# A change to a kernel

A Trainium2 kernel in Tile for eight cores. Each change is traced through the code before it is run; then its result is given, and at the end why.

## The inputs

From the reference program:

~~~python
kernel_name = 'mk_adj_preln_d1_adj_512_d36d89'
def setup_float32(seed: int = 0):
    np.random.seed(seed)
    _w = jnp.asarray
    def _rec_inputs():
        import jax
        import jax.numpy as jnp
        _gk = jax.random.key(0)
        x = -0.0002928 + 1 * jax.random.normal(jax.random.fold_in(_gk, 1), (16, 1024, 512), jnp.float32)
        _w = (1.0 + jnp.arange(1024, dtype=jnp.float32)) ** -0.5
        _w = _w / _w.mean()
        _pij = jnp.clip(0.00390625 * _w[:, None] * _w[None, :], 0.0, 1.0)
        _a = jax.random.uniform(jax.random.fold_in(_gk, 2), (1024, 1024)) < _pij
        _a = jnp.logical_or(_a, jnp.eye(1024, dtype=bool))
        _af = _a.astype(jnp.float32)
        adj = _af
        return x, adj
    x, adj = _rec_inputs()
    def _L0_gnn_setup():
        import jax, jax.numpy as jnp
        import numpy as np
        B, N, D = (4, 2048, 512)
        H, HD = (8, 64)
        key = jax.random.key(0)
        ks = jax.random.split(key, 6)
        x = jax.random.normal(ks[0], (B, N, D), dtype=jnp.float32)
        adj = (jax.random.uniform(ks[1], (N, N)) < 0.1).astype(jnp.float32)
        adj = jnp.maximum(adj, jnp.eye(N, dtype=jnp.float32))
        s = 0.02
        Wq = jax.random.normal(ks[2], (D, H * HD), dtype=jnp.float32) * s
        Wk = jax.random.normal(ks[3], (D, H * HD), dtype=jnp.float32) * s
        Wv = jax.random.normal(ks[4], (D, H * HD), dtype=jnp.float32) * s
        bq = jnp.zeros((H * HD,), dtype=jnp.float32)
        bk = jnp.zeros((H * HD,), dtype=jnp.float32)
        bv = jnp.zeros((H * HD,), dtype=jnp.float32)
        return {'x': x, 'adj': adj, 'Wq': Wq, 'bq': bq, 'Wk': Wk, 'bk': bk, 'Wv': Wv, 'bv': bv}
    _L0_gnn_all = _L0_gnn_setup()
    _L0_gnn_in = {k: v for k, v in _L0_gnn_all.items() if k in ('Wq', 'bq', 'Wk', 'bk', 'Wv', 'bv', )}
    del _L0_gnn_all
    return {
        "x": x,
        "adj": adj,
        "L0_gnn_Wq": _L0_gnn_in["Wq"],
        "L0_gnn_bq": _L0_gnn_in["bq"],
        "L0_gnn_Wk": _L0_gnn_in["Wk"],
        "L0_gnn_bk": _L0_gnn_in["bk"],
        "L0_gnn_Wv": _L0_gnn_in["Wv"],
        "L0_gnn_bv": _L0_gnn_in["bv"],
    }
def setup_inputs():
    return {k: jnp.asarray(v).astype(jnp.bfloat16) for k, v in setup_float32(0).items()}
~~~

## The kernel

This version passes the check below.

~~~python
import concourse.bass as bass
from concourse import mybir
BF = mybir.dt.bfloat16
F32 = mybir.dt.float32
ALU = mybir.AluOpType
ACT = mybir.ActivationFunctionType
GROUPS = [list(range(8))]
B, N, D, H, HD = 2, 1024, 512, 8, 64
def input_shard_spec():
    return {"x": (("core_a", "core_b", "hbm"), None, None)}
def kernel(tc, ins, outs):
    nc = tc.nc
    out = outs[0]
    x, adj = ins["x"], ins["adj"]
    from contextlib import ExitStack
    with ExitStack() as st:
        const = st.enter_context(tc.tile_pool(name="const", bufs=1))
        xp = st.enter_context(tc.tile_pool(name="xp", bufs=1))
        hp = st.enter_context(tc.tile_pool(name="hp", bufs=3))
        small = st.enter_context(tc.tile_pool(name="small", bufs=4))
        big = st.enter_context(tc.tile_pool(name="big", bufs=1))
        pt = st.enter_context(tc.tile_pool(name="pt", bufs=4))
        op = st.enter_context(tc.tile_pool(name="op", bufs=2))
        ev = st.enter_context(tc.tile_pool(name="ev", bufs=1))
        ps_s = st.enter_context(tc.tile_pool(name="ps_s", bufs=2, space=bass.MemoryType.PSUM))
        ps_av = st.enter_context(tc.tile_pool(name="ps_av", bufs=2, space=bass.MemoryType.PSUM))
        ps_m = st.enter_context(tc.tile_pool(name="ps_m", bufs=2, space=bass.MemoryType.PSUM))
        nc.scalar.preload_act_table_set("natural_log_exp_and_others")
        ident = const.tile([128, 128], BF, name="ident")
        nc.gpsimd.memset(ident[:], 0.0)
        nc.gpsimd.affine_select(
            out=ident[:], in_=ident[:], compare_op=ALU.not_equal, fill=1.0, base=0,
            pattern=[[-1, 128]], channel_multiplier=1)
        xt = [[xp.tile([128, 4, D], BF, name=f"x{b}{h}") for h in range(2)] for b in range(B)]
        def load_x(b, h):
            nc.sync.dma_start(
                out=xt[b][h][:],
                in_=x[b, h * 512:(h + 1) * 512, :].rearrange("(t p) d -> p t d", p=128))
        w = {}
        for nm in ("q", "k"):
            w[nm, 0] = const.tile([128, 4, 128], BF, name=f"w{nm}0")
            w[nm, 1] = const.tile([128, 4, 384], BF, name=f"w{nm}1")
        w["v"] = const.tile([128, 4, D], BF, name="wv")
        adjn = [const.tile([128, 4, N], BF, name=f"adjn{h}") for h in range(2)]
        def wsrc(nm):
            return ins[f"L0_gnn_W{nm}"][:, :].rearrange("(k p) c -> p k c", p=128)
        def load_adj(h):
            nc.scalar.dma_start(
                out=adjn[h][:], in_=adj[h * 512:(h + 1) * 512, :].rearrange("(t p) j -> p t j", p=128))
        load_x(0, 0)
        nc.scalar.dma_start(out=w["q", 0][:], in_=wsrc("q")[:, :, 0:128])
        nc.scalar.dma_start(out=w["k", 0][:], in_=wsrc("k")[:, :, 0:128])
        load_adj(0)
        load_x(0, 1)
        nc.sync.dma_start(out=w["v"][:], in_=wsrc("v"))
        nc.sync.dma_start(out=w["q", 1][:], in_=wsrc("q")[:, :, 128:512])
        nc.sync.dma_start(out=w["k", 1][:], in_=wsrc("k")[:, :, 128:512])
        load_adj(1)
        load_x(1, 0)
        load_x(1, 1)
        bq = const.tile([128, 4], BF, name="bq")
        bk = const.tile([128, 4], BF, name="bk")
        bv = const.tile([128, D], BF, name="bv")
        with nc.allow_non_contiguous_dma(reason="bias columns"):
            nc.gpsimd.dma_start(out=bq[:], in_=ins["L0_gnn_bq"][:].rearrange("(k p) -> p k", p=128))
            nc.gpsimd.dma_start(out=bk[:], in_=ins["L0_gnn_bk"][:].rearrange("(k p) -> p k", p=128))
        nc.gpsimd.dma_start(out=bv[:], in_=ins["L0_gnn_bv"][:].unsqueeze(0).broadcast_to([128, D]))
        eps = const.tile([128, 1], F32, name="eps")
        nc.vector.memset(eps[:], 1e-5)
        hT = [big.tile([128, 4, N], BF, name=f"hT{b}") for b in range(B)]
        qT = [[big.tile([128, N], BF, name=f"qT{b}{p}") for p in range(4)] for b in range(B)]
        kT = [[big.tile([128, N], BF, name=f"kT{b}{p}") for p in range(4)] for b in range(B)]
        v = [[big.tile([128, H, HD + 1], BF, name=f"v{b}{j}") for j in range(8)] for b in range(B)]
        maskT = [[big.tile([128, 512], BF, name=f"m{h}{j}") for j in range(8)] for h in range(2)]
        rz = big.tile([128, 2, 2, 8, 4], F32, name="rz")
        for b in range(B):
            for j in range(8):
                nc.gpsimd.memset(v[b][j][:, :, HD:HD + 1], 1.0)
        def ln(b, h):
            stats = small.tile([128, 4, 6], F32, name="stats")
            mv = small.tile([128, 4, 2], F32, name="mv")
            rstd = small.tile([128, 4], F32, name="rstd")
            for t in range(4):
                nc.vector.bn_stats(stats[:, t, :], xt[b][h][:, t, :])
                nc.vector.bn_aggr(mv[:, t, :], stats[:, t, :])
            nc.scalar.activation(rstd[:], mv[:, :, 1], ACT.Ln, bias=eps[:])
            nc.scalar.activation(rstd[:], rstd[:], ACT.Exp, scale=-0.5)
            hn = hp.tile([128, 4, D], BF, name="hn")
            if b == 0:
                for t in range(4):
                    nc.vector.tensor_scalar(
                        hn[:, t, :], xt[b][h][:, t, :], mv[:, t, 0:1], rstd[:, t:t + 1],
                        op0=ALU.subtract, op1=ALU.mult)
            else:
                nm = small.tile([128, 4], F32, name="nm")
                nc.vector.tensor_scalar(nm[:], mv[:, :, 0], -1.0, None, op0=ALU.mult)
                for t in range(4):
                    nc.gpsimd.tensor_scalar(
                        hn[:, t, :], xt[b][h][:, t, :], nm[:, t:t + 1], rstd[:, t:t + 1],
                        op0=ALU.add, op1=ALU.mult)
            for t2 in range(2):
                tp = ps_m.tile([128, 4, 256], BF, name="tp", tag="m")
                for k in range(4):
                    for u in range(2):
                        nc.tensor.transpose(
                            tp[:, k, u * 128:(u + 1) * 128],
                            hn[:, t2 * 2 + u, k * 128:(k + 1) * 128], ident[:])
                c0 = h * 512 + t2 * 256
                nc.vector.tensor_scalar(hT[b][:, :, c0:c0 + 256], tp[:], 0.0, None, op0=ALU.max)
        def qk(b, p, h, nm):
            ps = ps_m.tile([128, 512], F32, name="qkps", tag="m")
            wt = w[nm, 0][:] if p == 0 else w[nm, 1][:, :, (p - 1) * 128:p * 128]
            for k in range(4):
                nc.tensor.matmul(ps[:], wt[:, k, :], hT[b][:, k, h * 512:(h + 1) * 512],
                                 start=(k == 0), stop=(k == 3))
            dst, bias = (qT, bq) if nm == "q" else (kT, bk)
            nc.vector.tensor_scalar(dst[b][p][:, h * 512:(h + 1) * 512], ps[:],
                                    bias[:, p:p + 1], None, op0=ALU.add)
        def vproj(b, j):
            ps = ps_m.tile([128, 512], F32, name="vps", tag="m")
            for k in range(4):
                nc.tensor.matmul(ps[:], hT[b][:, k, j * 128:(j + 1) * 128], w["v"][:, k, :],
                                 start=(k == 0), stop=(k == 3))
            nc.vector.tensor_copy(v[b][j][:, :, 0:HD], ps[:].rearrange("p (h d) -> p h d", h=H))
        def mask(h, j2):
            tp = ps_m.tile([128, 2, 4, 128], BF, name="mtp", tag="m")
            for u in range(2):
                for t in range(4):
                    nc.tensor.transpose(
                        tp[:, u, t, :], adjn[h][:, t, (j2 * 2 + u) * 128:(j2 * 2 + u + 1) * 128], ident[:])
            for u in range(2):
                nc.vector.tensor_scalar(
                    maskT[h][j2 * 2 + u][:], tp[:, u].rearrange("p t c -> p (t c)"), 0.0, None,
                    op0=ALU.not_equal)
        def attn(b, h, p, ot):
            av = [ps_av.tile([128, 4, HD + 1], F32, name="av", tag="av") for _ in range(2)]
            for j in range(8):
                s = ps_s.tile([128, 2, 512], F32, name="s")
                for u in range(2):
                    r = slice(64 * u, 64 * u + 64)
                    nc.tensor.matmul(s[:, u, :], kT[b][p][r, j * 128:(j + 1) * 128],
                                     qT[b][p][r, h * 512:(h + 1) * 512], start=True, stop=True)
                e = pt.tile([128, 2, 512], BF, name="e")
                nc.scalar.activation(e[:], s[:], ACT.Exp, scale=0.125)
                em = pt.tile([128, 2, 512], BF, name="em")
                nc.vector.tensor_tensor(
                    em[:], e[:], maskT[h][j][:].unsqueeze(1).broadcast_to([128, 2, 512]), op=ALU.mult)
                for u in range(2):
                    for t in range(4):
                        nc.tensor.matmul(
                            av[u][:, t, :], em[:, u, t * 128:(t + 1) * 128], v[b][j][:, 2 * p + u, :],
                            start=(j == 0 and t == 0), stop=(j == 7), skip_group_check=True)
            for u in range(2):
                hd = 2 * p + u
                r = rz[:, b, h, hd, :]
                nc.vector.reciprocal(r, av[u][:, :, HD])
                nc.vector.tensor_tensor(
                    ot[:, :, hd * HD:(hd + 1) * HD], av[u][:, :, 0:HD],
                    r.unsqueeze(2).broadcast_to([128, 4, HD]), op=ALU.mult)
        def send(b, h, ot):
            of = op.tile([128, 4, D], BF, name="of")
            for t in range(4):
                nc.gpsimd.tensor_tensor(of[:, t, :], ot[:, t, :], xt[b][h][:, t, :], op=ALU.add)
            every = ev.tile([128, 8, 4 * D], BF, name="every")
            with tc.collective(replica_groups=GROUPS, shared_outs=[every[:]], sems=1) as cc:
                (recv,) = cc.sems
                inc = cc.remote_dma_broadcast_einops(
                    every[:], of[:].rearrange("p t d -> p (t d)"), remote_sem=recv, repeat="R p f -> S p R f")
                cc.wait_inc(recv, inc, acquire=[every[:]])
            for r in range(8):
                nc.sync.dma_start(
                    out=out[2 * r + b, h * 512:(h + 1) * 512, :].rearrange("(t p) d -> p t d", p=128),
                    in_=every[:, r, :].rearrange("p (t d) -> p t d", t=4))
        def prep_first(b):
            ln(b, 0)
            qk(b, 0, 0, "k")
            qk(b, 0, 0, "q")
            ln(b, 1)
            qk(b, 0, 1, "k")
        def residual(b, h):
            for t in range(4):
                nc.gpsimd.tensor_tensor(xt[b][h][:, t, :], xt[b][h][:, t, :], bv[:], op=ALU.add)
        prep_first(0)
        for j2 in range(4):
            mask(0, j2)
        for j in range(8):
            vproj(0, j)
        for b in range(B):
            for h in range(2):
                ot = op.tile([128, 4, D], BF, name="ot")
                residual(b, h)
                for p in range(4):
                    attn(b, h, p, ot)
                    if h == 0:
                        qk(b, p, 1, "q")
                        if p < 3:
                            qk(b, p + 1, 0, "k")
                            qk(b, p + 1, 0, "q")
                            qk(b, p + 1, 1, "k")
                        if b == 0:
                            mask(1, p)
                    elif b == 0:
                        if p == 0:
                            ln(1, 0)
                            ln(1, 1)
                        if p == 1:
                            qk(1, 0, 0, "k")
                            qk(1, 0, 0, "q")
                            qk(1, 0, 1, "k")
                            for j in range(4):
                                vproj(1, j)
                        if p == 2:
                            for j in range(4, 8):
                                vproj(1, j)
                send(b, h, ot)
~~~

## The check

Each version is built for the chip and then run in the instruction-level simulator with its race detector on. The run must end, and the outputs must be finite and agree with the reference within bounds. A version can fail by a data race, a semaphore race, a deadlock, NaN or inf, wrong values, a read of memory that it has not written, or a refusal by the build. The simulator fills memory that was never written with NaN and refuses most reads of bytes that still belong to an earlier tile. Tile gives a tile its slot at its first write; tiles of one tag take their slots in the order in which the code first writes them, while other ready work may be reordered; a deadlock over slots is found when the kernel is built.

## Change 1, to the kernel above

~~~diff
--- before.py
+++ after.py
@@ -1,30 +1,33 @@
+from contextlib import ExitStack
 import concourse.bass as bass
 from concourse import mybir
 BF = mybir.dt.bfloat16
 F32 = mybir.dt.float32
 ALU = mybir.AluOpType
 ACT = mybir.ActivationFunctionType
+ENG = mybir.EngineType
 GROUPS = [list(range(8))]
 B, N, D, H, HD = 2, 1024, 512, 8, 64
+RUN = 3
 def input_shard_spec():
     return {"x": (("core_a", "core_b", "hbm"), None, None)}
 def kernel(tc, ins, outs):
     nc = tc.nc
     out = outs[0]
     x, adj = ins["x"], ins["adj"]
-    from contextlib import ExitStack
     with ExitStack() as st:
         const = st.enter_context(tc.tile_pool(name="const", bufs=1))
         xp = st.enter_context(tc.tile_pool(name="xp", bufs=1))
-        hp = st.enter_context(tc.tile_pool(name="hp", bufs=3))
+        hp = st.enter_context(tc.tile_pool(name="hp", bufs=4))
+        a8 = st.enter_context(tc.tile_pool(name="a8", bufs=3))
         small = st.enter_context(tc.tile_pool(name="small", bufs=4))
         big = st.enter_context(tc.tile_pool(name="big", bufs=1))
-        pt = st.enter_context(tc.tile_pool(name="pt", bufs=4))
-        op = st.enter_context(tc.tile_pool(name="op", bufs=2))
-        ev = st.enter_context(tc.tile_pool(name="ev", bufs=1))
-        ps_s = st.enter_context(tc.tile_pool(name="ps_s", bufs=2, space=bass.MemoryType.PSUM))
-        ps_av = st.enter_context(tc.tile_pool(name="ps_av", bufs=2, space=bass.MemoryType.PSUM))
-        ps_m = st.enter_context(tc.tile_pool(name="ps_m", bufs=2, space=bass.MemoryType.PSUM))
+        ep = st.enter_context(tc.tile_pool(name="ep", bufs=18))
+        op = st.enter_context(tc.tile_pool(name="op", bufs=3))
+        ev = st.enter_context(tc.tile_pool(name="ev", bufs=2))
+        ring = st.enter_context(tc.tile_pool(name="ring", bufs=4, space=bass.MemoryType.PSUM))
+        def slot(name, dt=F32):
+            return ring.tile([128, 1024 if dt == F32 else 2048], dt, name=name, tag="r")
         nc.scalar.preload_act_table_set("natural_log_exp_and_others")
         ident = const.tile([128, 128], BF, name="ident")
         nc.gpsimd.memset(ident[:], 0.0)
@@ -32,184 +35,262 @@
             out=ident[:], in_=ident[:], compare_op=ALU.not_equal, fill=1.0, base=0,
             pattern=[[-1, 128]], channel_multiplier=1)
         xt = [[xp.tile([128, 4, D], BF, name=f"x{b}{h}") for h in range(2)] for b in range(B)]
-        def load_x(b, h):
-            nc.sync.dma_start(
-                out=xt[b][h][:],
-                in_=x[b, h * 512:(h + 1) * 512, :].rearrange("(t p) d -> p t d", p=128))
+        def load_x(b, h, pieces):
+            src = x[b, h * 512:(h + 1) * 512, :].rearrange("(t p) d -> p t d", p=128)
+            n = 4 // pieces
+            for i in range(pieces):
+                nc.sync.dma_start(out=xt[b][h][:, i * n:(i + 1) * n, :], in_=src[:, i * n:(i + 1) * n, :])
         w = {}
         for nm in ("q", "k"):
             w[nm, 0] = const.tile([128, 4, 128], BF, name=f"w{nm}0")
             w[nm, 1] = const.tile([128, 4, 384], BF, name=f"w{nm}1")
         w["v"] = const.tile([128, 4, D], BF, name="wv")
-        adjn = [const.tile([128, 4, N], BF, name=f"adjn{h}") for h in range(2)]
+        adjn = [a8.tile([128, 4, N], BF, name=f"adjn{h}", tag="a") for h in range(2)]
         def wsrc(nm):
             return ins[f"L0_gnn_W{nm}"][:, :].rearrange("(k p) c -> p k c", p=128)
         def load_adj(h):
-            nc.scalar.dma_start(
+            nc.sync.dma_start(
                 out=adjn[h][:], in_=adj[h * 512:(h + 1) * 512, :].rearrange("(t p) j -> p t j", p=128))
-        load_x(0, 0)
-        nc.scalar.dma_start(out=w["q", 0][:], in_=wsrc("q")[:, :, 0:128])
-        nc.scalar.dma_start(out=w["k", 0][:], in_=wsrc("k")[:, :, 0:128])
-        load_adj(0)
-        load_x(0, 1)
-        nc.sync.dma_start(out=w["v"][:], in_=wsrc("v"))
-        nc.sync.dma_start(out=w["q", 1][:], in_=wsrc("q")[:, :, 128:512])
-        nc.sync.dma_start(out=w["k", 1][:], in_=wsrc("k")[:, :, 128:512])
-        load_adj(1)
-        load_x(1, 0)
-        load_x(1, 1)
         bq = const.tile([128, 4], BF, name="bq")
         bk = const.tile([128, 4], BF, name="bk")
         bv = const.tile([128, D], BF, name="bv")
+        load_x(0, 0, 2)
+        nc.sync.dma_start(out=w["k", 0][:], in_=wsrc("k")[:, :, 0:128])
+        nc.sync.dma_start(out=w["q", 0][:], in_=wsrc("q")[:, :, 0:128])
+        load_x(0, 1, 2)
+        load_adj(0)
+        load_adj(1)
+        nc.sync.dma_start(out=w["k", 1][:], in_=wsrc("k")[:, :, 128:512])
+        nc.sync.dma_start(out=w["q", 1][:], in_=wsrc("q")[:, :, 128:512])
+        nc.sync.dma_start(out=w["v"][:], in_=wsrc("v"))
+        load_x(1, 0, 1)
+        load_x(1, 1, 1)
         with nc.allow_non_contiguous_dma(reason="bias columns"):
             nc.gpsimd.dma_start(out=bq[:], in_=ins["L0_gnn_bq"][:].rearrange("(k p) -> p k", p=128))
             nc.gpsimd.dma_start(out=bk[:], in_=ins["L0_gnn_bk"][:].rearrange("(k p) -> p k", p=128))
         nc.gpsimd.dma_start(out=bv[:], in_=ins["L0_gnn_bv"][:].unsqueeze(0).broadcast_to([128, D]))
         eps = const.tile([128, 1], F32, name="eps")
         nc.vector.memset(eps[:], 1e-5)
-        hT = [big.tile([128, 4, N], BF, name=f"hT{b}") for b in range(B)]
+        hT = [a8.tile([128, 4, N], BF, name=f"hT{b}", tag="a") for b in range(B)]
         qT = [[big.tile([128, N], BF, name=f"qT{b}{p}") for p in range(4)] for b in range(B)]
         kT = [[big.tile([128, N], BF, name=f"kT{b}{p}") for p in range(4)] for b in range(B)]
-        v = [[big.tile([128, H, HD + 1], BF, name=f"v{b}{j}") for j in range(8)] for b in range(B)]
-        maskT = [[big.tile([128, 512], BF, name=f"m{h}{j}") for j in range(8)] for h in range(2)]
-        rz = big.tile([128, 2, 2, 8, 4], F32, name="rz")
+        v = [[big.tile([128, 2, H, HD + 1], BF, name=f"v{b}{j}") for j in range(4)] for b in range(B)]
+        maskT = [[big.tile([128, 2, 512], BF, name=f"m{h}{j}") for j in range(4)] for h in range(2)]
+        rz = big.tile([128, 2, 4, 2, 2, 4], F32, name="rz")
         for b in range(B):
-            for j in range(8):
-                nc.gpsimd.memset(v[b][j][:, :, HD:HD + 1], 1.0)
-        def ln(b, h):
-            stats = small.tile([128, 4, 6], F32, name="stats")
-            mv = small.tile([128, 4, 2], F32, name="mv")
-            rstd = small.tile([128, 4], F32, name="rstd")
-            for t in range(4):
-                nc.vector.bn_stats(stats[:, t, :], xt[b][h][:, t, :])
+            for j in range(4):
+                nc.gpsimd.memset(v[b][j][:, :, :, HD:HD + 1], 1.0)
+        hns = {}
+        def ln_part(b, h, g, on_act):
+            stats = small.tile([128, 2, 6], F32, name="stats")
+            mv = small.tile([128, 2, 2], F32, name="mv")
+            rstd = small.tile([128, 2], F32, name="rstd")
+            nm = small.tile([128, 2], F32, name="nm")
+            hn = hp.tile([128, 2, D], BF, name="hn")
+            for t in range(2):
+                nc.vector.bn_stats(stats[:, t, :], xt[b][h][:, 2 * g + t, :])
                 nc.vector.bn_aggr(mv[:, t, :], stats[:, t, :])
             nc.scalar.activation(rstd[:], mv[:, :, 1], ACT.Ln, bias=eps[:])
             nc.scalar.activation(rstd[:], rstd[:], ACT.Exp, scale=-0.5)
-            hn = hp.tile([128, 4, D], BF, name="hn")
-            if b == 0:
-                for t in range(4):
-                    nc.vector.tensor_scalar(
-                        hn[:, t, :], xt[b][h][:, t, :], mv[:, t, 0:1], rstd[:, t:t + 1],
-                        op0=ALU.subtract, op1=ALU.mult)
-            else:
-                nm = small.tile([128, 4], F32, name="nm")
+            if b == 1:
                 nc.vector.tensor_scalar(nm[:], mv[:, :, 0], -1.0, None, op0=ALU.mult)
-                for t in range(4):
-                    nc.gpsimd.tensor_scalar(
-                        hn[:, t, :], xt[b][h][:, t, :], nm[:, t:t + 1], rstd[:, t:t + 1],
-                        op0=ALU.add, op1=ALU.mult)
-            for t2 in range(2):
-                tp = ps_m.tile([128, 4, 256], BF, name="tp", tag="m")
+            for t in range(2):
+                if b == 1:
+                    nc.gpsimd.tensor_scalar(hn[:, t, :], xt[b][h][:, 2 * g + t, :], nm[:, t:t + 1],
+                                            rstd[:, t:t + 1], op0=ALU.add, op1=ALU.mult)
+                else:
+                    nc.vector.tensor_scalar(hn[:, t, :], xt[b][h][:, 2 * g + t, :], mv[:, t, 0:1],
+                                            rstd[:, t:t + 1], op0=ALU.subtract, op1=ALU.mult)
+            hns[b, h, g] = hn
+        def T_pe(b, h):
+            tp = slot("tp", BF)
+            tv = tp[:].rearrange("p (g k c) -> p g k c", g=2, k=4)
+            for g in range(2):
                 for k in range(4):
                     for u in range(2):
-                        nc.tensor.transpose(
-                            tp[:, k, u * 128:(u + 1) * 128],
-                            hn[:, t2 * 2 + u, k * 128:(k + 1) * 128], ident[:])
-                c0 = h * 512 + t2 * 256
-                nc.vector.tensor_scalar(hT[b][:, :, c0:c0 + 256], tp[:], 0.0, None, op0=ALU.max)
-        def qk(b, p, h, nm):
-            ps = ps_m.tile([128, 512], F32, name="qkps", tag="m")
-            wt = w[nm, 0][:] if p == 0 else w[nm, 1][:, :, (p - 1) * 128:p * 128]
-            for k in range(4):
-                nc.tensor.matmul(ps[:], wt[:, k, :], hT[b][:, k, h * 512:(h + 1) * 512],
-                                 start=(k == 0), stop=(k == 3))
-            dst, bias = (qT, bq) if nm == "q" else (kT, bk)
-            nc.vector.tensor_scalar(dst[b][p][:, h * 512:(h + 1) * 512], ps[:],
-                                    bias[:, p:p + 1], None, op0=ALU.add)
-        def vproj(b, j):
-            ps = ps_m.tile([128, 512], F32, name="vps", tag="m")
-            for k in range(4):
-                nc.tensor.matmul(ps[:], hT[b][:, k, j * 128:(j + 1) * 128], w["v"][:, k, :],
-                                 start=(k == 0), stop=(k == 3))
-            nc.vector.tensor_copy(v[b][j][:, :, 0:HD], ps[:].rearrange("p (h d) -> p h d", h=H))
-        def mask(h, j2):
-            tp = ps_m.tile([128, 2, 4, 128], BF, name="mtp", tag="m")
-            for u in range(2):
-                for t in range(4):
-                    nc.tensor.transpose(
-                        tp[:, u, t, :], adjn[h][:, t, (j2 * 2 + u) * 128:(j2 * 2 + u + 1) * 128], ident[:])
-            for u in range(2):
-                nc.vector.tensor_scalar(
-                    maskT[h][j2 * 2 + u][:], tp[:, u].rearrange("p t c -> p (t c)"), 0.0, None,
-                    op0=ALU.not_equal)
-        def attn(b, h, p, ot):
-            av = [ps_av.tile([128, 4, HD + 1], F32, name="av", tag="av") for _ in range(2)]
+                        nc.tensor.transpose(tv[:, g, k, u * 128:(u + 1) * 128],
+                                            hns[b, h, g][:, u, k * 128:(k + 1) * 128], ident[:])
+            def evac():
+                for g in range(2):
+                    c0 = h * 512 + g * 256
+                    if b == 0:
+                        nc.scalar.activation(hT[b][:, :, c0:c0 + 256], tv[:, g], ACT.Relu)
+                    else:
+                        nc.vector.tensor_scalar(hT[b][:, :, c0:c0 + 256], tv[:, g], 0.0, None, op0=ALU.max)
+            return evac
+        def QK_pe(b, p, what, eng):
+            ps = slot("qk")
+            for i, (nm, h) in enumerate(what):
+                wt = w[nm, 0][:] if p == 0 else w[nm, 1][:, :, (p - 1) * 128:p * 128]
+                for k in range(4):
+                    nc.tensor.matmul(ps[:, i * 512:(i + 1) * 512], wt[:, k, :],
+                                     hT[b][:, k, h * 512:(h + 1) * 512], start=(k == 0), stop=(k == 3))
+            def evac():
+                def ev1(dst, src, bias):
+                    if eng == "act":
+                        nc.scalar.activation(dst, src, ACT.Identity, bias=bias)
+                    else:
+                        nc.vector.tensor_scalar(dst, src, bias, None, op0=ALU.add)
+                tgt = {"q": (qT, bq), "k": (kT, bk)}
+                if what[0][0] == what[1][0]:
+                    d, bias = tgt[what[0][0]]
+                    ev1(d[b][p][:], ps[:], bias[:, p:p + 1])
+                else:
+                    for i, (nm, h) in enumerate(what):
+                        d, bias = tgt[nm]
+                        ev1(d[b][p][:, h * 512:(h + 1) * 512], ps[:, i * 512:(i + 1) * 512], bias[:, p:p + 1])
+            return evac
+        def V_pe(b, j2, eng):
+            ps = slot("vps")
+            for i in range(2):
+                j = 2 * j2 + i
+                for k in range(4):
+                    nc.tensor.matmul(ps[:, i * 512:(i + 1) * 512], hT[b][:, k, j * 128:(j + 1) * 128],
+                                     w["v"][:, k, :], start=(k == 0), stop=(k == 3))
+            def evac():
+                src = ps[:].rearrange("p (i h d) -> p i h d", i=2, h=H)
+                for i in range(2):
+                    if eng == "act":
+                        nc.scalar.activation(v[b][j2][:, i, :, 0:HD], src[:, i], ACT.Identity)
+                    else:
+                        nc.vector.tensor_copy(v[b][j2][:, i, :, 0:HD], src[:, i])
+            return evac
+        def MT_pe(h, q):
+            tp = slot("mt", BF)
+            tv = tp[:].rearrange("p (g u t c) -> p g u t c", g=2, u=2, t=4)
+            for g in range(2):
+                for u in range(2):
+                    j = q * 4 + g * 2 + u
+                    for t in range(4):
+                        nc.tensor.transpose(tv[:, g, u, t, :], adjn[h][:, t, j * 128:(j + 1) * 128], ident[:])
+            def evac():
+                for g in range(2):
+                    nc.vector.tensor_scalar(maskT[h][q * 2 + g][:].rearrange("p u c -> p (u c)"),
+                                            tv[:, g].rearrange("p u t c -> p (u t c)"), 0.0, None,
+                                            op0=ALU.not_equal)
+            return evac
+        es = {}
+        def unit(u):
+            j = u % 8
+            h = (u // 8) % 2
+            p = (u // 16) % 4
+            b = u // 64
+            return b, p, h, j
+        def S_pe(u):
+            b, p, h, j = unit(u)
+            s = slot("s")
+            for i in range(2):
+                r = slice(64 * i, 64 * i + 64)
+                nc.tensor.matmul(s[:, i * 512:(i + 1) * 512], kT[b][p][r, j * 128:(j + 1) * 128],
+                                 qT[b][p][r, h * 512:(h + 1) * 512], start=True, stop=True)
+            e = ep.tile([128, 2, 512], BF, name="e")
+            nc.scalar.activation(e[:].rearrange("p a c -> p (a c)"), s[:], ACT.Exp, scale=0.125)
+            es[u] = e
+        def mask(u):
+            b, p, h, j = unit(u)
+            eng = nc.gpsimd if u % 4 == 1 else nc.vector
+            eng.tensor_tensor(
+                es[u][:], es[u][:],
+                maskT[h][j // 2][:, j % 2, :].unsqueeze(1).broadcast_to([128, 2, 512]), op=ALU.mult)
+        def AV_pe(g):
+            b, p, h, _ = unit(8 * g)
+            a = slot("av")
+            av = [a[:, i * 512:i * 512 + 260].rearrange("p (t c) -> p t c", t=4) for i in range(2)]
             for j in range(8):
-                s = ps_s.tile([128, 2, 512], F32, name="s")
-                for u in range(2):
-                    r = slice(64 * u, 64 * u + 64)
-                    nc.tensor.matmul(s[:, u, :], kT[b][p][r, j * 128:(j + 1) * 128],
-                                     qT[b][p][r, h * 512:(h + 1) * 512], start=True, stop=True)
-                e = pt.tile([128, 2, 512], BF, name="e")
-                nc.scalar.activation(e[:], s[:], ACT.Exp, scale=0.125)
-                em = pt.tile([128, 2, 512], BF, name="em")
-                nc.vector.tensor_tensor(
-                    em[:], e[:], maskT[h][j][:].unsqueeze(1).broadcast_to([128, 2, 512]), op=ALU.mult)
-                for u in range(2):
+                em = es.pop(8 * g + j)
+                for i in range(2):
                     for t in range(4):
                         nc.tensor.matmul(
-                            av[u][:, t, :], em[:, u, t * 128:(t + 1) * 128], v[b][j][:, 2 * p + u, :],
+                            av[i][:, t, :], em[:, i, t * 128:(t + 1) * 128], v[b][j // 2][:, j % 2, 2 * p + i, :],
                             start=(j == 0 and t == 0), stop=(j == 7), skip_group_check=True)
-            for u in range(2):
-                hd = 2 * p + u
-                r = rz[:, b, h, hd, :]
-                nc.vector.reciprocal(r, av[u][:, :, HD])
-                nc.vector.tensor_tensor(
-                    ot[:, :, hd * HD:(hd + 1) * HD], av[u][:, :, 0:HD],
-                    r.unsqueeze(2).broadcast_to([128, 4, HD]), op=ALU.mult)
-        def send(b, h, ot):
-            of = op.tile([128, 4, D], BF, name="of")
-            for t in range(4):
-                nc.gpsimd.tensor_tensor(of[:, t, :], ot[:, t, :], xt[b][h][:, t, :], op=ALU.add)
-            every = ev.tile([128, 8, 4 * D], BF, name="every")
-            with tc.collective(replica_groups=GROUPS, shared_outs=[every[:]], sems=1) as cc:
-                (recv,) = cc.sems
-                inc = cc.remote_dma_broadcast_einops(
-                    every[:], of[:].rearrange("p t d -> p (t d)"), remote_sem=recv, repeat="R p f -> S p R f")
-                cc.wait_inc(recv, inc, acquire=[every[:]])
-            for r in range(8):
-                nc.sync.dma_start(
-                    out=out[2 * r + b, h * 512:(h + 1) * 512, :].rearrange("(t p) d -> p t d", p=128),
-                    in_=every[:, r, :].rearrange("p (t d) -> p t d", t=4))
-        def prep_first(b):
-            ln(b, 0)
-            qk(b, 0, 0, "k")
-            qk(b, 0, 0, "q")
-            ln(b, 1)
-            qk(b, 0, 1, "k")
+            def evac():
+                ot = op.tile([128, 4, 128], BF, name="ot")
+                for i in range(2):
+                    r = rz[:, b, p, h, i, :]
+                    nc.vector.reciprocal(r, av[i][:, :, HD])
+                    nc.vector.tensor_tensor(
+                        ot[:, :, i * HD:(i + 1) * HD], av[i][:, :, 0:HD],
+                        r.unsqueeze(2).broadcast_to([128, 4, HD]), op=ALU.mult)
+                of = op.tile([128, 4, 128], BF, name="of")
+                nc.gpsimd.tensor_tensor(of[:], ot[:], xt[b][h][:, :, p * 128:(p + 1) * 128], op=ALU.add)
+                every = ev.tile([128, 8, 512], BF, name="every")
+                with tc.collective(replica_groups=GROUPS, shared_outs=[every[:]], sems=1) as cc:
+                    (recv,) = cc.sems
+                    inc = cc.remote_dma_broadcast_einops(
+                        every[:], of[:].rearrange("p t d -> p (t d)"), remote_sem=recv, repeat="R p f -> S p R f")
+                    cc.wait_inc(recv, inc, acquire=[every[:]])
+                for r in range(8):
+                    nc.sync.dma_start(
+                        out=out[2 * r + b, h * 512:(h + 1) * 512, p * 128:(p + 1) * 128].rearrange(
+                            "(t p) d -> p t d", p=128),
+                        in_=every[:, r, :].rearrange("p (t d) -> p t d", t=4))
+            return evac
         def residual(b, h):
             for t in range(4):
                 nc.gpsimd.tensor_tensor(xt[b][h][:, t, :], xt[b][h][:, t, :], bv[:], op=ALU.add)
-        prep_first(0)
+        F = []
+        def add(rel, dl, fn, *a):
+            F.append((dl, len(F), rel, fn, a))
+        add(0, 3, T_pe, 0, 1)
+        add(0, 3, MT_pe, 0, 1)
+        add(0, 3, QK_pe, 0, 0, (("k", 1), ("q", 1)), "act")
+        add(0, 6, MT_pe, 1, 0)
+        add(0, 9, MT_pe, 1, 1)
+        for p in range(1, 4):
+            d = (16 * p) // RUN * RUN
+            add(0, d, QK_pe, 0, p, (("k", 0), ("k", 1)), "dve")
+            add(0, d, QK_pe, 0, p, (("q", 0), ("q", 1)), "dve")
         for j2 in range(4):
-            mask(0, j2)
-        for j in range(8):
-            vproj(0, j)
-        for b in range(B):
-            for h in range(2):
-                ot = op.tile([128, 4, D], BF, name="ot")
-                residual(b, h)
-                for p in range(4):
-                    attn(b, h, p, ot)
-                    if h == 0:
-                        qk(b, p, 1, "q")
-                        if p < 3:
-                            qk(b, p + 1, 0, "k")
-                            qk(b, p + 1, 0, "q")
-                            qk(b, p + 1, 1, "k")
-                        if b == 0:
-                            mask(1, p)
-                    elif b == 0:
-                        if p == 0:
-                            ln(1, 0)
-                            ln(1, 1)
-                        if p == 1:
-                            qk(1, 0, 0, "k")
-                            qk(1, 0, 0, "q")
-                            qk(1, 0, 1, "k")
-                            for j in range(4):
-                                vproj(1, j)
-                        if p == 2:
-                            for j in range(4, 8):
-                                vproj(1, j)
-                send(b, h, ot)
+            add(0, 18, V_pe, 0, j2, "dve")
+        for h in range(2):
+            add(36, 54, T_pe, 1, h)
+        for p in range(4):
+            d = (64 + 16 * p) // RUN * RUN
+            add(50, d, QK_pe, 1, p, (("k", 0), ("k", 1)), "dve")
+            add(50, d, QK_pe, 1, p, (("q", 0), ("q", 1)), "dve")
+        for j2 in range(4):
+            add(54, 76, V_pe, 1, j2, "dve")
+        for g in range(16):
+            add(8 * g + 11, 8 * g + 18, AV_pe, g)
+        with tc.manual_schedule(engines={ENG.PE, ENG.Activation, ENG.DVE, ENG.Pool}):
+            ln_part(0, 0, 0, False)
+            ln_part(0, 0, 1, False)
+            T_pe(0, 0)()
+            QK_pe(0, 0, (("k", 0), ("q", 0)), "act")()
+            ln_part(0, 1, 0, False)
+            ln_part(0, 1, 1, False)
+            MT_pe(0, 0)()
+            NU = 128
+            u = 0
+            pending = sorted(F)
+            lns = {18: (0, 0), 21: (0, 1), 24: (1, 0), 27: (1, 1)}
+            res = {12: (0, 0), 15: (0, 1), 60: (1, 0), 66: (1, 1)}
+            while u < NU or pending:
+                n = min(RUN, NU - u)
+                us = list(range(u, u + n))
+                for k in us:
+                    S_pe(k)
+                u += n
+                evs = []
+                while True:
+                    c = [f for f in pending if f[2] <= u or n == 0]
+                    if not c:
+                        break
+                    f = c[0]
+                    if evs and f[0] > u and u < NU:
+                        break
+                    pending.remove(f)
+                    if evs:
+                        evs.pop()()
+                    fcount = True
+                    evs.append(f[3](*f[4]))
+                    if u < NU and f[0] > u:
+                        break
+                for k in us:
+                    mask(k)
+                for e in evs:
+                    e()
+                if u in lns:
+                    ln_part(1, *lns[u], False)
+                if u in res:
+                    residual(*res[u])
~~~

### Trace

1. The hunks, in order.
 - Imports, `ENG`, `RUN = 3`.
 - Pools: `hp` 4, new `a8` (3 slots, tag "a"), `ep` 18, `op` 3, `ev` 2, one PSUM `ring` of 4 slots, tag "r", two banks each.
 - Loads: x, the weights and `adj` all on sync, x in pieces; `adjn` and `hT` share tag "a".
 - `v` and `maskT` are reshaped in pairs of j; `rz` is reshaped too.
 - `ln` becomes `ln_part`; `T_pe`, `QK_pe`, `V_pe`, `MT_pe` each return an `evac`.
 - `attn` splits into `S_pe`, in-place `mask`, `AV_pe`; the send becomes 16 smaller collectives inside `AV_pe`'s evac.
 - A deadline list `F` drives a loop under `tc.manual_schedule`.

2. PSUM shapes. F32 1024 columns and BF 2048 columns are both 4 KiB, two banks; 4 × 2 = 8 banks, exactly PSUM. Does any output cross a bank? `QK_pe`, `V_pe` and `S_pe` write 512 fp32 per half; in `T_pe` one g is 4×256 bf16 = 2 KiB; in `MT_pe` one g is 2×4×128 bf16 = 2 KiB; `av` i occupies columns 512i to 512i+259. None crosses.

3. AV accumulation. `start=(j == 0 and t == 0)` is issued once per bank, since i selects the bank. The Trainium skill's PSUM page says such a matmul clears the bits of the whole bank in the quadrants it writes; M is 128, so all four. Then t = 1..3 at j = 0 overwrite, and later j accumulate. The group lies in its own tile, so no other start lands in its bank. Evac reads only the 260 written columns.

4. The "a" tag. First writes: adjn0, adjn1 by DMA, then hT0 by `T_pe(0, 0)()`: three slots. hT1 needs adjn0 (or adjn1) back. Is its last reader earlier in the order? That depends on the loop, run next.

5. Loop by hand. Every item with deadline ≤ u runs; otherwise at most one does.
 - u=3: T(0,1), MT(0,1), QK(0,0,k1q1), each evac before the next item, the last after the masks.
 - u=6: MT(1,0). u=9: MT(1,1). u=12: QK p1 k. u=15: QK p1 q.
 - u=18: V0–V3, then AV0.
 - 21 AV1; 24, 27 QK p2; 30 AV2; 33 QK p3 k; 36 AV3; 39 QK p3 q; 42 T(1,0); 45 AV4; 48 T(1,1); 51 AV5; 54, 57 QK b1 p0; 60 AV6; 63, 66 V; 69 AV7; 72, 75 V; 78 both QK b1 p1; 81 AV8; 84 AV9; 87, 90 QK p2; 93 AV10; 96 QK p3 k; 99 AV11; 102 QK p3 q; 108 AV12; 117 AV13; 123 AV14.
 - u=128 takes n=2; AV15 has release 131, so the n=0 pass takes it.
 MT(1,1) is at 9, so both adjn tiles are dead before T(1,0) at 42; step 4 closes.

6. Does `ep` with 18 slots block? Unit u needs e[u−18] released. It is enough that AV(g) precedes S(8g+18). The deadline alone would allow S(26) ahead of AV1, since 26 is not a multiple of 3. The table gives AV1 at 21, before S(26); AV2 at 30 against S(34); AV4 at 45 against S(50); AV7 at 69 against S(74); AV8 at 81, where S(80) is the last issued, against S(82); AV10 at 93 against 98; AV13 at 117 against 122. Every one is ahead.

7. Operands before use.
 - S(0..3) use k, q half 0 from the prologue. S(4) needs k half 1: its ACT evac closes the step u=3.
 - S(16) is in the step 15–17; QK p1 q is evacuated at the end of u=15. S(32) and S(48) follow 27 and 39. S(64) follows 57. S(80) is in the step 78–80; both p1 evacs are emitted by the end of u=78. S(96) and S(112) follow 90 and 102.
 - mask(4) follows MT(0,1); mask(8) follows MT(1,0) at u=6; mask(12) follows MT(1,1) at u=9.
 - AV0 follows V3's evac, popped before it; AV8 follows the b=1 V at 75.
 - AV g needs masks through 8g+7, and its release 8g+11 puts those in an earlier step (AV15: the n=0 pass).

8. Layer norm and residual. `lns` keys 18, 21, 24, 27 and `res` keys 12, 15, 60, 66 are multiples of 3 and all are met. The hn tiles for b=1 are made by 27, before T at 42 and 48, and the four b=0 hn tiles are read by 3. Residual (1,·) rewrites `xt` at 60 and 66, after its norm reads; AV8 adds it at 81. Residual (0,0) at 12 precedes AV0's evac, (0,1) at 15 precedes AV1's. `nm` is never written for b=0 and never read there.

9. Could the ring deadlock? Each `s` has its exp emitted at once, and every filler's evac is emitted by the end of its step. So at each new tile all but the latest tiles have their last reader earlier in the code. The one order runs forward: exps need S and e slots, masks need exps, evacs need matmuls, all earlier. No backward edge.

10. Indices. `maskT[h][q*2+g][:, u]` holds j = 4q+2g+u, read as j//2, j%2. `v[b][j2][:, i]` holds j = 2j2+i, likewise. `rz[:, b, p, h, i, :]` fits (2,4,2,2,4). Output columns p*128 with i*64 equal head 2p+i; `xt` is sliced the same way. `sorted(F)` never compares functions, because the index is unique.

11. Engines. Gpsimd takes masks, adds and norms in SBUF only. ACT reads PSUM for Relu and Identity; the ScalarE page names relu, copy and identity as filler in every set. Identity's bias is bf16 `bq`/`bk` [128,1]; that page allows per-partition pointer operands and the tables page says bf16 or fp32 operands work, though no line names a bias dtype on its own. A small build risk remains.

12. Collectives. `every` has two slots, with `shared_outs` and `acquire` as before, one sem per collective. A peer's write into a slot reused two collectives later must wait for this core's eight output DMAs; the collective's ready signal carries that, its code not being printed. All cores run one order and send before waiting, so no cross-core cycle shows. `of` has three slots and its reader is the broadcast.

13. SBUF, in KiB: const about 13.5, xp 16, hp 8, a8 24, big about 65, ep 36, op 6, ev 16; about 185 of 208. No issue.

14. Weighing: no fault was followed to a failure. The riskiest access is the exp write into a reused `e` slot; it is closed by AV being taken early enough in every trip of step 6. The residue is the collective reuse and the bf16 bias. Forecast: it passes.

Verdict before the run: it passes the check (chance of passing: 80 in 100).

### Result

The version passed the check.

## Why change 1 passed

A near version deadlocked:

~~~text
concourse.bass_interp.DeadlockException: Deadlock detected!
Tile av_564 (needed by I-565, InstMatmult from kernel.py::203) is waiting for a slot of tag 'r' of pool 'ring' (bufs=4); all of that tag's slots are held by vps_528, vps_537, vps_546, vps_555.
If the tiles on a line above must be live at the same time, raise bufs= for their tag or give some of them another tag.
Core 0, ins I-566, InstMatmult from kernel.py::203 deadlocked waiting for instruction I-565, InstMatmult from kernel.py::203 to start in instruction I-566
Core 0, ins I-567, InstMatmult from kernel.py::203 deadlocked waiting for instruction I-566, InstMatmult from kernel.py::203 to start in instruction I-567
[cut]
~~~

From that version to this one:

~~~diff
--- before.py
+++ after.py
@@ -281,4 +281,7 @@
                         break
                     pending.remove(f)
+                    if evs:
+                        evs.pop()()
+                    fcount = True
                     evs.append(f[3](*f[4]))
                     if u < NU and f[0] > u:
~~~

The place nearest to breaking is the step at `u` = 18 in the change's loop. There the `while True` loop takes `V_pe` four times (deadline 18) and then `AV_pe` for group 0, five ring tiles against `bufs=4`. Each `V_pe` only fills `vps`; its slot comes free after the reader inside `evac()` has been emitted and has run.

`if evs:` / `evs.pop()()` emits the previous filler's evac before the next filler's first matmul. So at most one filler's tile is without an emitted reader, and `for e in evs: e()` closes the last one after the masks.

The near version lacks those lines. All five fillers' matmuls came before any evac. Its message says so: `av_564` waits for a slot of tag 'r', and all four are held by `vps_528`, `vps_537`, `vps_546`, `vps_555`. Their readers come after the matmuls of `av_564` in that version's code, and they write `v[0][0]` to `v[0][3]`, which those matmuls read. A write that follows a read in the code waits for it, so each reader waits for group 0, and group 0 waits for a slot that only a reader can free. With more slots that version would still have read `v` before its values were written; the pop puts this right as well.

The rule comes from the message and the check's text: a tile takes its slot at its first write and, when all of that tag's slots are held, needs an earlier tile of its tag released. `fcount = True` is inert.

The trace in hindsight. The forecast was right. Step 9 decided it, but it did not name the pop on which its conclusion rests. Steps 5 and 7 had seen the pop ("each evac before the next item", "popped before it"); none of them set the five ring tiles of `u` = 18 against `bufs=4`.

A false inference: step 9, "every filler's evac is emitted by the end of its step. So at each new tile all but the latest tiles have their last reader earlier": the first sentence is equally true of the near version, which deadlocked, so the "So" does not follow. The conclusion holds here because of the pop before each next filler.

The bf16 bias doubt in step 11 and the reuse of `every` in step 12 are settled for the checker by the pass; on a chip, not run. Step 12 rested on collective code not printed. Its "send before waiting" is looser than the fact that `cc.wait_inc` by default holds no engine.

To carry over. When a change splits PSUM fill and evacuation under a fixed engine order, and a later fill's matmuls read what an earlier fill's evac writes, check that this evac is emitted before those matmuls, whatever `bufs` is, and count the ring tiles filled before the first evac is emitted in the worst step, and compare that with `bufs`; an evac by the end of the step is not enough.
